# A change to a kernel

A Trainium2 kernel in raw Bass. Each change is traced through the code before it is run; then its result is given, and at the end why.

## The inputs

From the reference program:

~~~python
kernel_name = 'mk_adaln_ffn_d1_seqx_r4_4272a4'
~~~

The reference program's inputs, by name, type and shape:

~~~text
x: float32 [128, 64, 1024]
cond_128: float32 [128, 128]
L0_cond_W0: float32 [128, 128]
L0_cond_b0: float32 [128]
L0_cond_W1: float32 [128, 128]
L0_cond_b1: float32 [128]
L0_cond_W2: float32 [128, 8]
L0_cond_b2: float32 [8]
L0_cond_weight: float32 [8, 64, 64, 1]
L0_cond_bias_k: float32 [8, 64]
L0_ffn_router_weight: float32 [64, 1024]
L0_ffn_router_bias: float32 [64]
L0_ffn_expert_bias: float32 [64, 1024]
~~~

## The kernel

This version passes the check below.

~~~python
import concourse.bass as bass
from concourse import mybir
from contextlib import ExitStack
FP32 = mybir.dt.float32
ALU = mybir.AluOpType
ACT = mybir.ActivationFunctionType
AX = mybir.AxisListType
P = 128
Q = 32
NQ = P // Q
B, C, H = 128, 64, 1024
K = 8
NE = 64
TOP = 8
D = 128
PAIR = P // C
NJ = B // PAIR
OT = 4
GT = 8
NG = NJ // GT
FIRST = [GT * g for g in range(NG)]
HB = H // Q
BANK = 512
HH = H // BANK
OS = 8
GS = C // OS
SLOTS = 26
EARLY = 2 * GT
OWN = 12
KEEP = 16
STEPS = 8
R_STEPS = 5
def adaln_ffn_kernel(nc, x, cond, w0, b0, w1, b1, w2, b2, weight, bias_k, router, router_bias, expert_bias, out):
    x_tiles = x.rearrange("b c h -> (b c) h").rearrange("(j p) h -> j p h", p=P)
    out_tiles = out.rearrange("b c h -> (b c) h").rearrange("(j p) h -> j p h", p=P)
    w_koi = weight.rearrange("k o i u -> k o (i u)")
    ctx = ExitStack()
    with ctx:
        def sb(name, shape):
            return ctx.enter_context(nc.sbuf_tensor(name, shape, FP32))
        def banks(name, n=1):
            return ctx.enter_context(nc.psum_tensor(name, [P, n * BANK], FP32))
        def sem(name):
            return ctx.enter_context(nc.semaphore(name))
        x_sb = sb("x_sb", [P, SLOTS, H])
        xT_sb = sb("xT_sb", [P, 2, HB // 2, GT, Q])
        out_sb = sb("out_sb", [P, OT, H])
        experts_sb = sb("experts_sb", [P, H])
        zp_sb = sb("zp_sb", [P, GT, P])
        z_halves = sb("z_halves", [P, GT, 2, NE])
        z_sb = z_halves[:, :, 0, :]
        logit_bias = sb("logit_bias", [P, GT, NE])
        scores = sb("scores", [P, GT, NE])
        shares = sb("shares", [P, GT + 1, NE])
        row_max = sb("row_max", [P, GT])
        top8 = sb("top8", [P, GT, TOP])
        sums = sb("sums", [P, 2, GT])
        inv_sums = sb("inv_sums", [P, 2, GT])
        w_inv = sb("w_inv", [P, GT])
        w_sum = sb("w_sum", [P, KEEP])
        out_bias = sb("out_bias", [P, KEEP])
        sT_sb = sb("sT_sb", [P, GT, P])
        aT_own = sb("aT_own", [P, OWN, C])
        aT_all = sb("aT_all", [P, NJ, C])
        row_terms = sb("row_terms", [P, 2 * NE + NJ])
        r_sum, rb_all, ab_all = row_terms[:, 0:NE], row_terms[:, NE:2 * NE], row_terms[:, 2 * NE:]
        rT4 = sb("rT4", [P, HB, NE])
        ident = sb("ident", [P, P])
        ident_pair = sb("ident_pair", [P, C])
        ones = sb("ones", [P, P])
        act_warm = sb("act_warm", [P, 1])
        own_slice = sb("own_slice", [P, OS])
        w2_sb = sb("w2_sb", [D, K])
        att_shifted, att_exp = sb("att_shifted", [B, K]), sb("att_exp", [B, K])
        att_max, att_total, att_inv = sb("att_max", [B, 1]), sb("att_total", [B, 1]), sb("att_inv", [B, 1])
        attT_sb = sb("attT_sb", [P, NJ])
        att_diag = sT_sb[:].rearrange("p t n -> p (t n)")[:, 0:OS * NJ].rearrange("p (s j) -> p s j", s=OS)
        w_rows = out_sb[:, 0, :].rearrange("p (s a i) -> p s a i", s=GS, a=PAIR)
        router_rep = [out_sb[:, 1, :], out_sb[:, 2, :]]
        cond_sb, condT_sb, w0_sb, w1_sb, h1T_sb, h2T_sb, wide, rows_b = [out_sb[:, 3, P * n:P * n + P] for n in range(8)]
        att_wide = wide.rearrange("b (p k s) -> b p k s", p=PAIR, k=K)
        bias_rows = rows_b.rearrange("p (a o) -> p a o", a=PAIR)
        rows_free = scores[0:1].rearrange("p t e -> p (t e)")
        b0_row, b1_row, b2_row, rb_row = (rows_free[:, 0:D], rows_free[:, D:2 * D], rows_free[:, 2 * D:2 * D + K],
                                          rows_free[:, 3 * D:3 * D + NE])
        r_part = zp_sb[0:Q].rearrange("p t (c e) -> p (t c) e", e=NE)
        sT_last = xT_sb[:, 0].rearrange("p c t r -> p (c t r)")[:, 0:GT * P].rearrange("p (t n) -> p t n", t=GT)
        p_ps = banks("p_ps", NQ)
        out_ps = [banks("out_ps0", HH), banks("out_ps1", HH)]
        z_ps, logit_ps, sT_ps = p_ps[:, 0:2 * BANK], p_ps[:, BANK:2 * BANK], p_ps[:, 2 * BANK:4 * BANK]
        condT_ps, h1_ps = out_ps[0][:, 0:B], out_ps[0][:, BANK:BANK + B]
        h2_ps, att_ps = out_ps[1][:, 0:B], out_ps[1][:, BANK:BANK + K]
        attT_ps, terms_ps = out_ps[0][:, 0:B], p_ps[:, 2 * BANK:2 * BANK + 2 * NE + NJ]
        early_ps = p_ps[:, 0:2 * BANK]
        late_ps = [out_ps[s // HH][:, BANK * (s % HH):BANK * (s % HH + 1)] for s in range(2 * HH)]
        cond_loaded = sem("cond_loaded")
        net_loaded = [sem(f"net_loaded{layer}") for layer in range(3)]
        mats_loaded = sem("mats_loaded")
        router_loaded, rb_loaded = [sem("router_a_loaded"), sem("router_b_loaded")], sem("rb_loaded")
        experts_loaded = sem("experts_loaded")
        x_loaded = [sem(f"x_loaded{s}") for s in range(SLOTS)]
        stored = [sem(f"stored{k}") for k in range(OT)]
        consts_set = sem("consts_set")
        zeros_set = sem("zeros_set")
        net_pe, net_act, net_dve = sem("net_pe"), sem("net_act"), sem("net_dve")
        attT_kept, early_diag, late_diag = sem("attT_kept"), sem("early_diag"), sem("late_diag")
        rT4_ready, r_part_added = sem("rT4_ready"), sem("r_part_added")
        small_done, small_kept = sem("small_done"), sem("small_kept")
        last_kept = sem("last_kept")
        dve_consts = sem("dve_consts")
        early_done, early_kept = sem("early_done"), sem("early_kept")
        late_done, late_kept = sem("late_done"), sem("late_kept")
        xT_ready = [sem("xT_low_ready"), sem("xT_high_ready")]
        half_done, zp_done, zp_kept = sem("half_done"), sem("zp_done"), sem("zp_kept")
        z_done, z_halves_kept, z_kept = sem("z_done"), sem("z_halves_kept"), sem("z_kept")
        logits_done, logits_kept = sem("logits_done"), sem("logits_kept")
        logit_bias_ready, logit_bias_scaled = sem("logit_bias_ready"), sem("logit_bias_scaled")
        shifted_ready, exp_ready = sem("shifted_ready"), sem("exp_ready")
        shares_ready = sem("shares_ready")
        sT_done, sT_kept = sem("sT_done"), sem("sT_kept")
        head, chain = sem("head"), sem("chain")
        out_bias_ready, aT_own_ready = sem("out_bias_ready"), sem("aT_own_ready")
        out_begun, out_done, out_kept = sem("out_begun"), sem("out_done"), sem("out_kept")
        def ring_parts(start, n, size):
            at = start % size
            cut = min(n, size - at)
            return [(at, 0, cut)] + ([(0, cut, n)] if cut < n else [])
        TAIL = FIRST[NG - 2]
        p_low, p_high = p_ps[:, 0:HH * BANK], p_ps[:, HH * BANK:2 * HH * BANK]
        even, odd = out_ps[0][:], out_ps[1][:]
        TAIL_HOME = [even, odd, p_low, p_high, even, odd, p_low, even] + 2 * [odd, p_high, p_low, even]
        def out_bank(j):
            return TAIL_HOME[j - TAIL] if j >= TAIL else (even, odd)[j % 2]
        def sT_of(g):
            return sT_last if g == NG - 1 else sT_sb[:]
        def sT_bank(g):
            return out_ps[1][:, 0:GT * P] if g == 0 else p_high if g == NG - 1 else sT_ps
        block = ctx.enter_context(nc.Block())
        @block.sync
        def _(sp):
            def load_x(j):
                sp.dma_start(x_sb[:, j % SLOTS, :], x_tiles[j]).then_inc(x_loaded[j % SLOTS], 16)
            sp.dma_start(cond_sb, cond).then_inc(cond_loaded, 16)
            sp.dma_start(w0_sb, w0).then_inc(net_loaded[0], 16)
            for part in range(2):
                sp.dma_start(router_rep[part], router[Q * part:Q * part + Q, :].unsqueeze(0).to_broadcast([NQ, Q, H])).then_inc(router_loaded[part], 16)
            for j in range(2 * GT):
                load_x(j)
            for p in range(PAIR):
                sp.dma_start(experts_sb[C * p:C * p + C, :], expert_bias).then_inc(experts_loaded, 16)
            for j in range(2 * GT, SLOTS):
                load_x(j)
            for j in range(NJ):
                if j + SLOTS < NJ:
                    sp.wait_ge(out_done, j + 1)
                    load_x(j + SLOTS)
                sp.wait_ge(out_kept, j + 1)
                if j < NJ - PAIR:
                    sp.dma_start(out_tiles[j], out_sb[:, j % OT, :]).then_inc(stored[j % OT], 16)
                else:
                    sp.dma_start(out_tiles[j][:, 0:BANK], out_sb[:, j % OT, 0:BANK]).then_inc(stored[j % OT], 16)
                    sp.wait_ge(last_kept, j - NJ + PAIR + 1)
                    sp.dma_start(out_tiles[j][:, BANK:H], out_sb[:, j % OT, BANK:H]).then_inc(stored[j % OT], 16)
            for k in range(OT):
                sp.wait_ge(stored[k], 16 * (NJ // OT) + (16 if k >= OT - PAIR else 0))
        @block.gpsimd
        def _(pool):
            pool.memset(ident[:], 0.0).then_inc(consts_set, 1)
            pool.wait_ge(consts_set, 1)
            pool.affine_select(out=ident[:], in_=ident[:], compare_op=ALU.not_equal, fill=1.0, base=0,
                               pattern=[[-1, P]], channel_multiplier=1).then_inc(consts_set, 1)
            pool.memset(ones[:], 1.0).then_inc(consts_set, 1)
            for p in range(PAIR):
                rows = slice(C * p, C * p + C)
                pool.dma_start(w_rows[rows, :, p, :], w_koi.rearrange("k (s g) i -> (k s) g i", g=GS)).then_inc(mats_loaded, 16)
                pool.dma_start(bias_rows[rows, p, :],
                               bias_k.unsqueeze(1).to_broadcast([K, OS, C])).then_inc(mats_loaded, 16)
            pool.wait_ge(dve_consts, 1)
            pool.wait_ge(attT_kept, 2)
            for tiles, diag_set in ((slice(0, EARLY), early_diag), (slice(EARLY, NJ), late_diag)):
                n = tiles.stop - tiles.start
                pool.tensor_tensor(att_diag[:, :, tiles], attT_sb[:, tiles].unsqueeze(1).to_broadcast([P, OS, n]),
                                   own_slice[:].unsqueeze(2).to_broadcast([P, OS, n]), ALU.mult).then_inc(diag_set, 1)
            width = HB // 2
            pool.wait_ge(rT4_ready, 2)
            pool.tensor_tensor(r_part, rT4[0:Q, 0:width, :], rT4[0:Q, width:HB, :], ALU.add).then_inc(r_part_added, 1)
            for n in range(1, R_STEPS):
                width //= 2
                pool.wait_ge(r_part_added, n)
                pool.tensor_tensor(r_part[:, 0:width], r_part[:, 0:width], r_part[:, width:2 * width], ALU.add).then_inc(r_part_added, 1)
            pool.wait_ge(small_kept, 1)
            for g in range(NG):
                if g >= 1:
                    pool.wait_ge(logits_kept, g)
                pool.tensor_tensor(logit_bias[:], ab_all[:, FIRST[g]:FIRST[g] + GT].unsqueeze(2).to_broadcast([P, GT, NE]),
                                   r_sum.unsqueeze(1).to_broadcast([P, GT, NE]), ALU.mult).then_inc(logit_bias_scaled, 1)
                pool.wait_ge(logit_bias_scaled, g + 1)
                pool.tensor_tensor(logit_bias[:], logit_bias[:], rb_all.unsqueeze(1).to_broadcast([P, GT, NE]),
                                   ALU.add).then_inc(logit_bias_ready, 1)
                pool.wait_ge(z_halves_kept, g + 1)
                pool.tensor_tensor(z_sb, z_sb, z_halves[:, :, 1, :], ALU.add).then_inc(z_kept, 1)
        @block.scalar
        def _(act):
            def keep_zp(g):
                act.wait_ge(zp_done, g + 1)
                if g >= 1:
                    act.wait_ge(z_done, g)
                else:
                    act.wait_ge(small_done, 1)
                nc.scalar.activation(zp_sb[:].rearrange("p t (q r) -> p q t r", q=NQ),
                                     p_ps[:].rearrange("p (q n) -> p q n", q=NQ)[:, :, 0:Q * GT].rearrange("p q (t r) -> p q t r", t=GT),
                                     ACT.Copy).then_inc(zp_kept, 1)
            def keep_z(g):
                act.wait_ge(z_done, g + 1)
                if g >= 1:
                    act.wait_ge(logits_done, g)
                nc.scalar.activation(z_halves[:], z_ps.rearrange("p (t s e) -> p t s e", t=GT, s=2), ACT.Copy).then_inc(z_halves_kept, 1)
            def keep_sT(g):
                act.wait_ge(sT_done, g + 1)
                if 1 <= g < NG - 1:
                    act.wait_ge(out_done, FIRST[g])
                nc.scalar.activation(sT_of(g), sT_bank(g).rearrange("p (t n) -> p t n", t=GT), ACT.Copy).then_inc(sT_kept, 1)
            def exponentials(g):
                act.wait_ge(shifted_ready, g + 1)
                nc.scalar.activation(scores[:], scores[:], ACT.Exp).then_inc(exp_ready, 1)
            def keep_pair(g, pair):
                for j in (FIRST[g] + 2 * pair, FIRST[g] + 2 * pair + 1):
                    cols = slice(0, BANK if j >= NJ - PAIR else H)
                    act.wait_ge(out_bias_ready, g + 1)
                    if j >= OT:
                        act.wait_ge(stored[j % OT], 16 * (j // OT))
                    act.wait_ge(out_done, j + 1)
                    nc.scalar.activation(out_sb[:, j % OT, cols], out_bank(j)[:, cols], ACT.Identity, bias=out_bias[:, j % KEEP:j % KEEP + 1],
                                         scale=w_sum[:, j % KEEP:j % KEEP + 1]).then_inc(out_kept, 1)
            def keep_late(s):
                act.wait_ge(late_done, s + 1)
                nc.scalar.activation(aT_all[:, EARLY:NJ, :].rearrange("p j (a s) -> p a j s", s=GS)[:, :, :, s],
                                     late_ps[s % 4][:, 0:OS * (NJ - EARLY)].rearrange("p (a j) -> p a j", a=OS),
                                     ACT.Copy).then_inc(late_kept, 1)
            act.dma_start(w2_sb[:], w2).then_inc(net_loaded[2], 16)
            act.dma_start(w1_sb, w1).then_inc(net_loaded[1], 16)
            act.dma_start(b0_row, b0.unsqueeze(0)).then_inc(net_loaded[0], 16)
            act.dma_start(b1_row, b1.unsqueeze(0)).then_inc(net_loaded[1], 16)
            act.dma_start(b2_row, b2.unsqueeze(0)).then_inc(net_loaded[2], 16)
            act.wait_ge(consts_set, 3)
            nc.scalar.activation(act_warm[:], ones[:, 0:1], ACT.Gelu)
            act.dma_start(rb_row, router_bias.unsqueeze(0)).then_inc(rb_loaded, 16)
            act.wait_ge(net_pe, 2)
            nc.scalar.activation(h1T_sb, h1_ps, ACT.Gelu).then_inc(net_act, 1)
            act.wait_ge(net_pe, 3)
            nc.scalar.activation(h2T_sb, h2_ps, ACT.Gelu).then_inc(net_act, 1)
            nc.scalar.activation(act_warm[:], ones[:, 0:1], ACT.Exp)
            act.wait_ge(net_dve, 3)
            nc.scalar.activation(att_exp[:], att_shifted[:], ACT.Exp).then_inc(net_act, 1)
            act.wait_ge(net_pe, 5)
            for p in range(PAIR):
                rows = slice(C * p, C * p + C)
                nc.scalar.activation(attT_sb[rows, :], attT_ps[rows].rearrange("r (j p) -> r p j", p=PAIR)[:, p, :],
                                     ACT.Copy).then_inc(attT_kept, 1)
            for h in range(HH):
                act.wait_ge(early_done, h + 1)
                nc.scalar.activation(aT_all[:, 0:EARLY, :].rearrange("p j (a s) -> p s a j", s=GS)[:, GS // HH * h:GS // HH * (h + 1)],
                                     early_ps[:, BANK * h:BANK * (h + 1)].rearrange("p (s a j) -> p s a j", s=GS // HH, a=OS),
                                     ACT.Copy).then_inc(early_kept, 1)
            keep_late(0)
            keep_late(1)
            act.wait_ge(small_done, 1)
            nc.scalar.activation(row_terms[:], terms_ps, ACT.Copy).then_inc(small_kept, 1)
            keep_late(2)
            keep_late(3)
            keep_zp(0)
            keep_z(0)
            keep_late(4)
            keep_late(5)
            exponentials(0)
            keep_late(6)
            keep_late(7)
            for g in range(1, NG):
                if g >= 2:
                    keep_pair(g - 2, 2)
                keep_zp(g)
                if g >= 2:
                    keep_pair(g - 2, 3)
                keep_sT(g - 1)
                keep_z(g)
                if g == NG - 1:
                    exponentials(g)
                keep_pair(g - 1, 0)
                if g < NG - 1:
                    exponentials(g)
                keep_pair(g - 1, 1)
            keep_pair(NG - 2, 2)
            keep_sT(NG - 1)
            keep_pair(NG - 2, 3)
            for pair in range(4):
                keep_pair(NG - 1, pair)
        @block.vector
        def _(dve):
            def turn_pair(g, half, pair):
                j, t = FIRST[g] + 2 * pair, 2 * pair
                if pair == 0 and g >= 1:
                    dve.wait_ge((half_done, zp_done)[half], g)
                if half == 0:
                    for k in (j, j + 1):
                        dve.wait_ge(x_loaded[k % SLOTS], 16 * (k // SLOTS + 1))
                last = nc.vector.transpose(xT_sb[:, half, :, t:t + 2, :].rearrange("p c t r -> p t c r"),
                                           x_sb[:, j % SLOTS:j % SLOTS + 2, H // 2 * half:H // 2 * (half + 1)].rearrange("p t (c r) -> p t c r", r=Q))
                if pair == GT // 2 - 1:
                    last.then_inc(xT_ready[half], 1)
            def turn(g, half):
                for pair in range(GT // 2):
                    turn_pair(g, half, pair)
            def turn_router(part):
                dve.wait_ge(router_loaded[part], 16)
                nc.vector.transpose(rT4[:, :, Q * part:Q * part + Q], router_rep[part].rearrange("p (c r) -> p c r", r=Q)).then_inc(rT4_ready, 1)
            for p in range(PAIR):
                rows = slice(C * p, C * p + C)
                nc.vector.memset(bias_rows[rows, 1 - p, :], 0.0)
                last = nc.vector.memset(w_rows[rows, :, 1 - p, :], 0.0)
            last.then_inc(zeros_set, 1)
            dve.wait_ge(consts_set, 2)
            nc.vector.tensor_reduce(own_slice[:], ident[:].rearrange("p (q s) -> p s q", s=OS), AX.X, ALU.add).then_inc(dve_consts, 1)
            nc.vector.tensor_reduce(ident_pair[:], ident[:].rearrange("p (a c) -> p c a", a=PAIR), AX.X, ALU.add).then_inc(dve_consts, 1)
            dve.wait_ge(net_pe, 1)
            nc.vector.tensor_copy(condT_sb, condT_ps).then_inc(net_dve, 1)
            turn_router(0)
            dve.wait_ge(net_pe, 4)
            nc.vector.tensor_reduce(att_max[:], att_ps, AX.X, ALU.max).then_inc(net_dve, 1)
            dve.wait_ge(net_dve, 2)
            nc.vector.tensor_scalar(att_shifted[:], att_ps, att_max[:, 0:1], None, ALU.subtract).then_inc(net_dve, 1)
            turn_router(1)
            dve.wait_ge(net_act, 3)
            nc.vector.tensor_reduce(att_total[:], att_exp[:], AX.X, ALU.add).then_inc(net_dve, 1)
            dve.wait_ge(net_dve, 4)
            nc.vector.reciprocal(att_inv[:], att_total[:]).then_inc(net_dve, 1)
            dve.wait_ge(net_dve, 5)
            nc.vector.tensor_scalar(att_wide,
                                    att_exp[:].unsqueeze(1).unsqueeze(3).to_broadcast([B, PAIR, K, OS]),
                                    att_inv[:, 0:1], None, ALU.mult).then_inc(net_dve, 1)
            for pair in range(GT // 2):
                turn_pair(0, 0, pair)
                turn_pair(0, 1, pair)
            turn(1, 0)
            turn(1, 1)
            dve.wait_ge(early_kept, HH)
            dve.wait_ge(small_kept, 1)
            for g in range(NG):
                n, start = GT, FIRST[g]
                kept = shares[:, 1:n + 1]
                def step(m):
                    dve.wait_ge(chain, STEPS * g + m)
                dve.wait_ge(logit_bias_ready, g + 1)
                dve.wait_ge(logits_done, g + 1)
                nc.vector.tensor_tensor(scores[:, 0:n], logit_ps[:, 0:NE * n].rearrange("p (t e) -> p t e", t=n), logit_bias[:, 0:n],
                                        ALU.add).then_inc(logits_kept, 1)
                dve.wait_ge(logits_kept, g + 1)
                nc.vector.tensor_reduce(row_max[:, 0:n], scores[:, 0:n], AX.X, ALU.max).then_inc(head, 1)
                dve.wait_ge(head, g + 1)
                nc.vector.tensor_tensor(scores[:, 0:n], scores[:, 0:n], row_max[:, 0:n].unsqueeze(2).to_broadcast([P, n, NE]),
                                        ALU.subtract).then_inc(shifted_ready, 1)
                dve.wait_ge(exp_ready, g + 1)
                nc.vector.tensor_reduce(sums[:, 0, 0:n], scores[:, 0:n], AX.X, ALU.add).then_inc(chain, 1)
                for k in range(n):
                    last = nc.vector.max(top8[:, k, :], scores[:, k, :])
                last.then_inc(chain, 1)
                step(2)
                nc.vector.tensor_reduce(sums[:, 1, 0:n], top8[:, 0:n], AX.X, ALU.add).then_inc(chain, 1)
                if g >= 1:
                    dve.wait_ge(sT_done, g)
                for k in range(n):
                    last = nc.vector.match_replace(shares[:, k + 1, :], top8[:, k, :], scores[:, k, :], 0.0)
                last.then_inc(chain, 1)
                step(3)
                nc.vector.reciprocal(inv_sums[:, :, 0:n], sums[:, :, 0:n]).then_inc(chain, 1)
                step(4)
                nc.vector.tensor_tensor(kept, scores[:, 0:n], kept, ALU.subtract).then_inc(chain, 1)
                step(5)
                if start + n > KEEP:
                    dve.wait_ge(out_kept, start + n - KEEP)
                nc.vector.tensor_tensor(w_inv[:, 0:n], sums[:, 0, 0:n], inv_sums[:, 1, 0:n], ALU.mult)
                for at, a, b in ring_parts(start, n, KEEP):
                    last = nc.vector.tensor_tensor(w_sum[:, at:at + b - a], sums[:, 1, a:b], inv_sums[:, 0, a:b], ALU.mult)
                last.then_inc(chain, 1)
                step(6)
                nc.vector.tensor_tensor(kept, kept, inv_sums[:, 1, 0:n].unsqueeze(2).to_broadcast([P, n, NE]),
                                        ALU.mult).then_inc(chain, 1)
                step(7)
                for at, a, b in ring_parts(start, n, KEEP):
                    last = nc.vector.tensor_tensor(out_bias[:, at:at + b - a], w_sum[:, at:at + b - a], ab_all[:, start + a:start + b], ALU.mult)
                last.then_inc(out_bias_ready, 1)
                step(8)
                nc.vector.tensor_copy(shares[:, 0], shares[:, n]).then_inc(shares_ready, 1)
                if start + n > OWN:
                    dve.wait_ge(out_done, start + n - OWN)
                for k in range(n):
                    last = nc.vector.scalar_tensor_tensor(aT_own[:, (start + k) % OWN, :], ident_pair[:], w_inv[:, k:k + 1],
                                                          aT_all[:, start + k, :], ALU.mult, ALU.add)
                last.then_inc(aT_own_ready, 1)
                if g + 2 < NG:
                    turn(g + 2, 0)
                    turn(g + 2, 1)
            for j in range(NJ - PAIR, NJ):
                dve.wait_ge(stored[j % OT], 16 * (j // OT))
                dve.wait_ge(out_done, j + 1)
                nc.vector.tensor_scalar(out_sb[:, j % OT, BANK:H], out_bank(j)[:, BANK:H], w_sum[:, j % KEEP:j % KEEP + 1],
                                        out_bias[:, j % KEEP:j % KEEP + 1], ALU.mult, ALU.add).then_inc(last_kept, 1)
        @block.tensor
        def _(pe):
            def make_half(g, half):
                pe.wait_ge(xT_ready[half], g + 1)
                if half == 0:
                    if g >= 1:
                        pe.wait_ge(z_kept, g)
                        pe.wait_ge(logits_kept, g)
                    if g >= 3:
                        pe.wait_ge(sT_kept, g - 1)
                for m in range(HB // 4):
                    for q in range(NQ):
                        for s in range(2):
                            last = nc.tensor.matmul(p_ps[NE * s:NE * s + NE, BANK * q:BANK * q + Q * GT],
                                                    rT4[Q * q:Q * q + Q, HB // 2 * half + 2 * m + s, :],
                                                    xT_sb[Q * q:Q * q + Q, half, 2 * m + s].rearrange("p t r -> p (t r)"),
                                                    start=(half == 0 and m == 0), stop=(half == 1 and m == HB // 4 - 1),
                                                    tile_position=(Q * q, NE * s))
                last.then_inc((half_done, zp_done)[half], 1)
            def make_z(g):
                pe.wait_ge(zp_kept, g + 1)
                for t in range(GT):
                    last = nc.tensor.transpose(z_ps[:, P * t:P * t + P], zp_sb[:, t, :], ident[:])
                last.then_inc(z_done, 1)
            def make_sT(g):
                pe.wait_ge(shares_ready, g + 1)
                for t in range(GT):
                    last = nc.tensor.transpose(sT_bank(g)[:, P * t:P * t + P], shares[:, t:t + 2, :].rearrange("p t e -> p (t e)"), ident[:])
                last.then_inc(sT_done, 1)
            def make_logits(g):
                pe.wait_ge(z_kept, g + 1)
                for t in range(GT):
                    for b in range(PAIR):
                        rows = slice(C * b, C * b + C)
                        last = nc.tensor.matmul(logit_ps[rows, NE * t:NE * t + NE], aT_all[rows, FIRST[g] + t, :],
                                                z_sb[rows, t, :], start=True, stop=True)
                last.then_inc(logits_done, 1)
            def out_turn(g, k, turn):
                j = FIRST[g] + k
                s, into, sT = j % SLOTS, out_bank(j), sT_of(g)
                own, own_low, own_high = j % OWN, (k + 1) % GT, k
                if turn == 0:
                    pe.wait_ge(aT_own_ready, g + 1)
                    pe.wait_ge(sT_kept, g + 1)
                    if j in (TAIL + 2, TAIL + 3):
                        pe.wait_ge(logits_kept, NG)
                        pe.wait_ge(sT_kept, NG - 1)
                    elif j in (TAIL + 7, TAIL + 8):
                        pe.wait_ge(out_kept, j - 2)
                    elif j >= TAIL + 4:
                        pe.wait_ge(out_kept, j - 3)
                    elif j >= 2:
                        pe.wait_ge(out_kept, j - 1)
                else:
                    pe.wait_ge(out_begun, j + 1)
                first, last = turn == 0, turn == 1
                low, high = slice(0, C), slice(C, P)
                to_a, to_b = slice(BANK * turn, BANK * turn + BANK), slice(BANK - BANK * turn, 2 * BANK - BANK * turn)
                nc.tensor.matmul(into[low, to_a], aT_own[low, own, :], x_sb[low, s, to_a],
                                 start=first, stop=last)
                nc.tensor.matmul(into[low, to_b], sT[high, own_high, low], experts_sb[high, to_b],
                                 start=first, stop=last)
                nc.tensor.matmul(into[high, to_a], sT[low, own_low, high], experts_sb[low, to_a],
                                 start=first, stop=last)
                done = nc.tensor.matmul(into[high, to_b], aT_own[high, own, :], x_sb[high, s, to_b],
                                        start=first, stop=last)
                done.then_inc(out_done if last else out_begun, 1)
            def out_pair(g, pair):
                for turn in range(2):
                    for k in (2 * pair, 2 * pair + 1):
                        out_turn(g, k, turn)
            def make_late(s):
                if s >= 4:
                    pe.wait_ge(late_kept, s - 3)
                nc.tensor.matmul(late_ps[s % 4][:, 0:OS * (NJ - EARLY)], w_rows[:, s, :, :].rearrange("p a i -> p (a i)"),
                                 att_diag[:, :, EARLY:NJ], start=True, stop=True).then_inc(late_done, 1)
            pe.wait_ge(consts_set, 3)
            pe.wait_ge(cond_loaded, 16)
            nc.tensor.transpose(condT_ps, cond_sb, ident[:]).then_inc(net_pe, 1)
            pe.wait_ge(net_loaded[0], 32)
            nc.tensor.matmul(h1_ps, b0_row, ones[0:1, 0:B], start=True, stop=False)
            pe.wait_ge(net_dve, 1)
            nc.tensor.matmul(h1_ps, w0_sb, condT_sb, start=False, stop=True).then_inc(net_pe, 1)
            pe.wait_ge(net_loaded[1], 32)
            nc.tensor.matmul(h2_ps, b1_row, ones[0:1, 0:B], start=True, stop=False)
            pe.wait_ge(net_act, 1)
            nc.tensor.matmul(h2_ps, w1_sb, h1T_sb, start=False, stop=True).then_inc(net_pe, 1)
            pe.wait_ge(net_loaded[2], 32)
            nc.tensor.matmul(att_ps, ones[0:1, 0:B], b2_row, start=True, stop=False)
            pe.wait_ge(net_act, 2)
            nc.tensor.matmul(att_ps, h2T_sb, w2_sb[:], start=False, stop=True).then_inc(net_pe, 1)
            pe.wait_ge(net_dve, 6)
            nc.tensor.transpose(attT_ps, wide, ident[:]).then_inc(net_pe, 1)
            pe.wait_ge(zeros_set, 1)
            pe.wait_ge(mats_loaded, 16 * 2 * PAIR)
            pe.wait_ge(early_diag, 1)
            for s in range(GS):
                last = nc.tensor.matmul(early_ps[:, P * s:P * s + P], w_rows[:, s, :, :].rearrange("p a i -> p (a i)"),
                                        att_diag[:, :, 0:EARLY], start=True, stop=True)
                if (s + 1) % (GS // HH) == 0:
                    last.then_inc(early_done, 1)
            pe.wait_ge(late_diag, 1)
            pe.wait_ge(attT_kept, 2)
            make_late(0)
            make_late(1)
            pe.wait_ge(rb_loaded, 16)
            nc.tensor.matmul(terms_ps[:, NE:2 * NE], ones[0:1, :], rb_row, start=True, stop=True)
            nc.tensor.matmul(terms_ps[:, 2 * NE:], rows_b, att_diag[:, 0, :], start=True, stop=True)
            pe.wait_ge(r_part_added, R_STEPS)
            nc.tensor.matmul(terms_ps[:, 0:NE], ones[0:Q, :], r_part[:, 0, :], start=True, stop=True).then_inc(small_done, 1)
            make_late(2)
            make_late(3)
            pe.wait_ge(rT4_ready, 2)
            pe.wait_ge(early_kept, HH)
            pe.wait_ge(small_kept, 1)
            make_half(0, 0)
            make_half(0, 1)
            make_late(4)
            make_z(0)
            make_late(5)
            make_logits(0)
            make_late(6)
            make_late(7)
            for g in range(1, NG):
                make_half(g, 0)
                if g >= 2:
                    out_pair(g - 2, 2)
                make_half(g, 1)
                if g >= 2:
                    out_pair(g - 2, 3)
                if g == 1:
                    pe.wait_ge(late_kept, GS)
                    pe.wait_ge(experts_loaded, 16 * PAIR)
                pe.wait_ge(zp_kept, g + 1)
                make_sT(g - 1)
                make_z(g)
                if g == NG - 1:
                    make_logits(g)
                out_pair(g - 1, 0)
                if g < NG - 1:
                    make_logits(g)
                out_pair(g - 1, 1)
            out_pair(NG - 2, 2)
            pe.wait_ge(out_kept, TAIL + 4)
            make_sT(NG - 1)
            out_pair(NG - 2, 3)
            for pair in range(4):
                out_pair(NG - 1, pair)
_INS = ['x', 'cond_128', 'L0_cond_W0', 'L0_cond_b0', 'L0_cond_W1', 'L0_cond_b1', 'L0_cond_W2', 'L0_cond_b2',
        'L0_cond_weight', 'L0_cond_bias_k', 'L0_ffn_router_weight', 'L0_ffn_router_bias', 'L0_ffn_expert_bias']
_OUTS = [((B, C, H), 'float32')]
def kernel(**inputs):
    import numpy as _np
    import concourse.bacc as _bacc
    from concourse import mybir as _mybir
    from concourse.bass_utils import run_bass_kernel_spmd as _run
    nc = _bacc.Bacc("TRN2", target_bir_lowering=False, num_devices=1)
    arrays, args = {}, []
    for name in _INS:
        a = _np.ascontiguousarray(inputs[name])
        arrays[f"in_{name}_dram"] = a
        args.append(nc.dram_tensor(f"in_{name}_dram", a.shape, _mybir.dt.from_np(a.dtype), kind="ExternalInput").ap())
    for i, (shape, dtype) in enumerate(_OUTS):
        dt = _mybir.dt.from_np(_np.dtype(dtype))
        args.append(nc.dram_tensor(f"out_{i}_dram", shape, dt, kind="ExternalOutput").ap())
    adaln_ffn_kernel(nc, *args)
    r = _run(nc, [arrays], core_ids=[0])
    got = tuple(r.results[0][f"out_{i}_dram"] for i in range(len(_OUTS)))
    return got[0]
~~~

## The check

Each version is built for the chip and then run in the instruction-level simulator with its race detector on. The run must end, and the outputs must be finite and agree with the reference within bounds. A version can fail by a data race, a semaphore race, a deadlock, NaN or inf, wrong values, a read of memory that it has not written, or a refusal by the build. The simulator fills memory that was never written with NaN and refuses most reads of bytes that still belong to an earlier tile. The race detector takes semaphore waits and drains, with what follows from them, as order. Queue order serves between TensorE's matmuls and transposes, except in the row-tile case below; on another engine it does not order a compute instruction's write after an earlier compute instruction's read, whatever the distance. It also counts as data races, when nothing orders them, two engines on one PSUM bank and 32-partition quadrant, reads included; two matmuls from different row tiles of one tiling mode into one bank and quadrant; and two Pool instructions in which different Q7 cores both read or both write the same 16 partitions, the cores being counted from each operand's start partition. A wait on an engine's compute instruction covers its earlier compute instructions. Most reads of SBUF or PSUM bytes last written under another tensor's name are refused, padding included.

## Change 1, to the kernel above

~~~diff
--- before.py
+++ after.py
@@ -215,23 +215,26 @@
                 if g >= 1:
                     act.wait_ge(logits_done, g)
                 nc.scalar.activation(z_halves[:], z_ps.rearrange("p (t s e) -> p t s e", t=GT, s=2), ACT.Copy).then_inc(z_halves_kept, 1)
-            def keep_sT(g):
-                act.wait_ge(sT_done, g + 1)
+            def keep_sT(g, part):
+                act.wait_ge(sT_done, 2 * g + part + 1)
                 if 1 <= g < NG - 1:
                     act.wait_ge(out_done, FIRST[g])
-                nc.scalar.activation(sT_of(g), sT_bank(g).rearrange("p (t n) -> p t n", t=GT), ACT.Copy).then_inc(sT_kept, 1)
+                tiles = slice(GT // 2 * part, GT // 2 * (part + 1))
+                nc.scalar.activation(sT_of(g)[:, tiles], sT_bank(g).rearrange("p (t n) -> p t n", t=GT)[:, tiles], ACT.Copy).then_inc(sT_kept, 1)
             def exponentials(g):
                 act.wait_ge(shifted_ready, g + 1)
                 nc.scalar.activation(scores[:], scores[:], ACT.Exp).then_inc(exp_ready, 1)
+            def keep_out(j):
+                cols = slice(0, BANK if j >= NJ - PAIR else H)
+                act.wait_ge(out_bias_ready, j // GT + 1)
+                if j >= OT:
+                    act.wait_ge(stored[j % OT], 16 * (j // OT))
+                act.wait_ge(out_done, j + 1)
+                nc.scalar.activation(out_sb[:, j % OT, cols], out_bank(j)[:, cols], ACT.Identity, bias=out_bias[:, j % KEEP:j % KEEP + 1],
+                                     scale=w_sum[:, j % KEEP:j % KEEP + 1]).then_inc(out_kept, 1)
             def keep_pair(g, pair):
-                for j in (FIRST[g] + 2 * pair, FIRST[g] + 2 * pair + 1):
-                    cols = slice(0, BANK if j >= NJ - PAIR else H)
-                    act.wait_ge(out_bias_ready, g + 1)
-                    if j >= OT:
-                        act.wait_ge(stored[j % OT], 16 * (j // OT))
-                    act.wait_ge(out_done, j + 1)
-                    nc.scalar.activation(out_sb[:, j % OT, cols], out_bank(j)[:, cols], ACT.Identity, bias=out_bias[:, j % KEEP:j % KEEP + 1],
-                                         scale=w_sum[:, j % KEEP:j % KEEP + 1]).then_inc(out_kept, 1)
+                keep_out(FIRST[g] + 2 * pair)
+                keep_out(FIRST[g] + 2 * pair + 1)
             def keep_late(s):
                 act.wait_ge(late_done, s + 1)
                 nc.scalar.activation(aT_all[:, EARLY:NJ, :].rearrange("p j (a s) -> p a j s", s=GS)[:, :, :, s],
@@ -280,8 +283,11 @@
                     keep_pair(g - 2, 2)
                 keep_zp(g)
                 if g >= 2:
-                    keep_pair(g - 2, 3)
-                keep_sT(g - 1)
+                    keep_out(FIRST[g - 1] - 2)
+                keep_sT(g - 1, 0)
+                if g >= 2:
+                    keep_out(FIRST[g - 1] - 1)
+                keep_sT(g - 1, 1)
                 keep_z(g)
                 if g == NG - 1:
                     exponentials(g)
@@ -290,7 +296,8 @@
                     exponentials(g)
                 keep_pair(g - 1, 1)
             keep_pair(NG - 2, 2)
-            keep_sT(NG - 1)
+            keep_sT(NG - 1, 0)
+            keep_sT(NG - 1, 1)
             keep_pair(NG - 2, 3)
             for pair in range(4):
                 keep_pair(NG - 1, pair)
@@ -366,7 +373,7 @@
                 step(2)
                 nc.vector.tensor_reduce(sums[:, 1, 0:n], top8[:, 0:n], AX.X, ALU.add).then_inc(chain, 1)
                 if g >= 1:
-                    dve.wait_ge(sT_done, g)
+                    dve.wait_ge(sT_done, 2 * g)
                 for k in range(n):
                     last = nc.vector.match_replace(shares[:, k + 1, :], top8[:, k, :], scores[:, k, :], 0.0)
                 last.then_inc(chain, 1)
@@ -413,7 +420,7 @@
                         pe.wait_ge(z_kept, g)
                         pe.wait_ge(logits_kept, g)
                     if g >= 3:
-                        pe.wait_ge(sT_kept, g - 1)
+                        pe.wait_ge(sT_kept, 2 * (g - 1))
                 for m in range(HB // 4):
                     for q in range(NQ):
                         for s in range(2):
@@ -432,7 +439,8 @@
                 pe.wait_ge(shares_ready, g + 1)
                 for t in range(GT):
                     last = nc.tensor.transpose(sT_bank(g)[:, P * t:P * t + P], shares[:, t:t + 2, :].rearrange("p t e -> p (t e)"), ident[:])
-                last.then_inc(sT_done, 1)
+                    if (t + 1) % (GT // 2) == 0:
+                        last.then_inc(sT_done, 1)
             def make_logits(g):
                 pe.wait_ge(z_kept, g + 1)
                 for t in range(GT):
@@ -447,10 +455,10 @@
                 own, own_low, own_high = j % OWN, (k + 1) % GT, k
                 if turn == 0:
                     pe.wait_ge(aT_own_ready, g + 1)
-                    pe.wait_ge(sT_kept, g + 1)
+                    pe.wait_ge(sT_kept, 2 * g + (1 if 0 < g < NG - 1 and k + 1 < GT // 2 else 2))
                     if j in (TAIL + 2, TAIL + 3):
                         pe.wait_ge(logits_kept, NG)
-                        pe.wait_ge(sT_kept, NG - 1)
+                        pe.wait_ge(sT_kept, 2 * (NG - 1))
                     elif j in (TAIL + 7, TAIL + 8):
                         pe.wait_ge(out_kept, j - 2)
                     elif j >= TAIL + 4:
~~~

### Trace

1. Diff hunks, in order.
- `keep_sT(g, part)`: waits `sT_done` for `2 * g + part + 1` and copies four of the eight tiles from `sT_bank(g)` to `sT_of(g)`. There are now two `sT_kept` increments per group.
- `keep_out(j)`: the body of `keep_pair`, per tile. It touches `out_sb`, `out_bank(j)`, `w_sum`, `out_bias` and `out_kept`.
- Act loop: tile `FIRST[g-1]-2`, sT part 0, tile `FIRST[g-1]-1`, sT part 1. The tail gets two calls for group 7.
- DVE: `match_replace` waits `sT_done` for `2 * g`.
- PE `make_half`: waits `sT_kept` for `2 * (g - 1)`.
- PE `make_sT`: increments after t=3 and t=7.
- PE `out_turn`: waits `2*g+1` for k=0,1,2 in groups 1..6 and `2*g+2` otherwise. Tiles 50 and 51 wait `2 * (NG - 1)`.

2. Counts. `make_sT(g)` takes `sT_done` to 2g+1, then 2g+2. Group 0 gives 1, 2; group 3 gives 7, 8; group 7 gives 15, 16. `keep_sT` asks for exactly these values. Calls run for g-1 = 0..6 in the loop and for 7 in the tail, so `sT_kept` ends at 16. Every wait on either semaphore has been rescaled: DVE `2 * g`, `make_half`, and `out_turn` in two places. PE alone increments one and Act alone the other, so no wait can be met by a stranger's increment.

3. Does part 0's read share a bank with the transposes still running? Tiles t=0..3 fill columns 0..511 of `sT_bank(g)`, and t=4..7 fill 512..1023. For groups 1..6 those are p_ps banks 2 and 3, for group 0 the two banks of `out_ps[1]`, and for group 7 the banks of `p_high`. Act reads one bank while PE writes the other. `make_z(g)` follows in p_ps banks 0 and 1. The matmuls start and complete in program order, so the increment at t=3 covers t=0..2. No bank is shared.

4. Which sT tiles does each out tile read? `own_low = (k + 1) % GT` and `own_high = k`. k=0 reads 0,1; k=1 reads 1,2; k=2 reads 2,3: all part 0. k=3 reads 3,4 and fails `k+1 < 4`, so it waits for 2g+2. k=7 reads 7,0 with the full wait. While PE reads tiles 0..3 of `sT_sb`, Act may write tiles 4..7, which are other bytes. Both parts wait `out_done` for `FIRST[g]` before overwriting the previous group's `sT_sb`, so the old readers are finished.

5. Group 0 is different: its sT lies in `out_ps[1]`, where tile 1 goes. The condition `0 < g` is false, so tiles 0 and 1 wait for 2 and both reads are over first. `sT_sb` also holds `att_diag`, read by the late and terms matmuls. `sT_done` at 1 comes from a later PE instruction than those, which covers the overwrite, under the same tensor name.

6. Previously the full `sT_kept` wait for tile `FIRST[g-1]` also implied that tile `FIRST[g-1]-1` had been kept. Did any line lean on that? Take g=3: Act runs keep 14, sT(2,0), keep 15, sT(2,1). PE tile 16 goes to even; it waits `out_kept` for 15, so tile 14 in even has been read. Tile 17 goes to odd and waits for 16, so tile 15 has been read. These direct waits also separate the different row tiles that write one bank. The ring writes of `w_sum` and `out_bias` in group g wait `out_kept` for `FIRST[g-1]` directly. `aT_own` and x reloads rest on `out_done`.

7. `make_half(g)` overwrites banks 2 and 3. For g=3 it waits for 4: groups 0 and 1 complete, both parts. For g=7 it waits for 12: groups 0..5. Group 2's half finds no sT in p_ps, since sT(0) was in `out_ps[1]` and sT(1) comes later.

8. Deadlock in the middle, g=3. Act at sT(2,0) needs `out_done` 16 and `sT_done` 5. PE must run `out_pair(1,3)`: tile 14 wants `out_kept` 13, tile 15 wants 14, so tiles through 13 are kept; `keep_pair(1, 2)` kept 12 and 13 earlier. Then `zp_kept` 4, set by `keep_zp(3)` earlier, and `shares_ready` 3. DVE group 2 needs `exp_ready` 3, done in Act's previous iteration, and `out_kept` 8. Its earlier `turn(3, ...)` is complete, as `zp_done` 4 already came. Nothing asks for tile 15 to be kept, so moving that keep behind part 0 makes no cycle. SP waiting on `out_kept` 16 holds back later loads, not group 3's x.

9. Last loop trip, g=7. Act: keep 46, sT(6,0) on `sT_done` 13, keep 47, sT(6,1), then `keep_z(7)`. PE: `make_sT(6)`, `make_z(7)`, `make_logits(7)` on `z_kept` 8, which comes after `keep_z(7)`; PE needs no later Act step for sT. Tile 48 wants `out_kept` 47, tile 49 wants 48. Tile 50 goes to `p_low` and 51 to `p_high`, which held sT(6); both wait `sT_kept` 14, meaning both parts of group 6.

10. Tail. PE waits `out_kept` 52 before `make_sT(7)`, so tile 51 has left `p_high`. Act keeps 52 and 53, then both parts of group 7, then 54 and 55. PE tile 54 wants 51 and tile 55 wants 53; both can arrive before the sT copies. Tile 56 wants `sT_kept` 16, and so does tile 57, whose home is `p_high`. `sT_last` overlays `xT_sb` half 0, whose readers in `make_half(7,0)` precede `make_sT(7)` on PE; group 7 has no further turn.

11. DVE's shares: group g's `match_replace` waits `sT_done` for 2g, which is both halves of `make_sT(g-1)`. At g=1 that is 2 and at g=7 it is 14. The later copy to `shares[:, 0]` is behind the same wait.

12. Operands: the sliced copies are [128, 4, 128] fp32, PSUM to SBUF on Act, with dim 0 untouched, so they are legal. No space is added. `keep_out` uses `j // GT + 1`; for j=15 that is 2, the old `g + 1` with g=1.

13. Weighing: no fault was found. The riskiest new access is the out matmuls for k=0..2 reading `sT_sb` while Act writes the second half; the `k+1 < GT // 2` condition confines them to tiles 0..3. The next is tile `FIRST[g-1]+1` overwriting odd, closed by `pe.wait_ge(out_kept, j - 1)`. The forecast is that the version passes.

Verdict before the run: it passes the check (chance of passing: 95 in 100).

### Result

The version passed the check. It also gave the right result on a Trainium2 chip.

## Why change 1 passed

A near version failed with a data race:

~~~text
PsumBankConflict: PSUM bank conflict (core 0): PE WRITE(out_ps1) and the earlier Activation READ(out_ps1) both use PSUM bank 7, partitions 0-31, and nothing orders them: the earlier instruction is Activation instruction #30 and engine PE is only synchronized with Activation instructions through #29.
Prior Instruction I-425 : ACT Activation wait:S[sT_done]>=2 out=[dt.float32@sT_sb_set+512:[[1024, 128], [1, 512]]] in=[dt.float32@out_ps1_set+512:[[1024, 128], [1, 512]], 0, 1, 0] func=ActivationFunctionType.Copy  update:S[sT_kept]++1
[cut]
~~~

From that version to this one:

~~~diff
--- before.py
+++ after.py
@@ -456,5 +456,5 @@
                 if turn == 0:
                     pe.wait_ge(aT_own_ready, g + 1)
-                    pe.wait_ge(sT_kept, 2 * g + (1 if k + 1 < GT // 2 else 2))
+                    pe.wait_ge(sT_kept, 2 * g + (1 if 0 < g < NG - 1 and k + 1 < GT // 2 else 2))
                     if j in (TAIL + 2, TAIL + 3):
                         pe.wait_ge(logits_kept, NG)
~~~

The weak place is group 0. `sT_bank(0)` is `out_ps[1]`, and tile 1 accumulates into the same tensor because `out_bank(1)` is `odd`. Part 0 of the copy reads columns 0..511 and part 1 reads 512..1023. For j=1 no `out_kept` branch applies, so only the `sT_kept` wait stands between the copy and the matmuls.

In the near version k=1 waited for `sT_kept` 1, since `k + 1 < GT // 2`. That covers part 0 alone. The message names the rest: Activation #30, waiting `sT_done` >= 2, reads `out_ps1` from +512, while PE writes bank 7 and is synchronized only through #29. The writer is likely tile 1's turn 0 matmul into `into[low, to_b]`, which covers columns 512..1023 on partitions 0..63.

The line here, `2 * g + (1 if 0 < g < NG - 1 and k + 1 < GT // 2 else 2)`, makes group 0 wait for 2. It also makes group 7 wait for 16, where sT comes from `p_high` and tile 57 goes back there; that pair under the shorter wait is not run. Groups 1..6 may use the early wait: tiles k=0..2 read only sT tiles 0..3, and their homes are all outside `p_high`; tile 51 (k=3), which does go to `p_high`, waits for `sT_kept` 14.

The deciding rule, two engines on one bank and quadrant, is in the PSUM page of the Trainium skill and in the message.

The trace in hindsight. The forecast was right. Step 5 decided it: group 0's sT lies in `out_ps[1]`, "where tile 1 goes", and the condition gives the full wait of 2. Step 10 did the same for group 7, with tile 57 on `p_high` behind `sT_kept` 16. Step 4 confined k=0..2 to tiles 0..3 and step 3 kept the first copy off the bank still being transposed. The pass settles, for the simulator, the order and deadlock questions of steps 6 and 8; no step rested on left-out lines.

To carry over. When a copy out of PSUM is split so that consumers may start after its first part, check for every group not only which copied tiles a consumer reads but whether its own output goes to a bank the second part still reads; groups with a special bank need their own case.
